# Node-table product rebuilt from split float32r operands: three-slot x buffers, a subtract on GpSimd, and a two-tile lag on TensorE

A Trainium2 kernel in raw Bass, reviewed for correctness before it was run.

## The reference

~~~python
import numpy as np
import jax
import jax.numpy as jnp
def _softmax(x, axis=-1):
    return jax.nn.softmax(x, axis=axis)
def _gelu(x):
    return jax.nn.gelu(x, approximate=True)
def _silu(x):
    return jax.nn.silu(x)
def _sigmoid(x):
    return jax.nn.sigmoid(x)
def _layernorm(x, axis=-1, eps=1e-05):
    m = jnp.mean(x, axis=axis, keepdims=True)
    v = jnp.var(x, axis=axis, keepdims=True)
    return (x - m) / jnp.sqrt(v + eps)
def _scatter_add(tgt, idx, src, axis=0):
    return tgt.at[idx].add(src)
def _segment_sum(src, seg, n):
    return jax.ops.segment_sum(src, seg, n)
kernel_name = 'mk_gnn_resnorm_d2_gnn_r16_c739b2'
def setup_inputs(seed: int=0):
    np.random.seed(seed)
    _w = jnp.asarray
    def _rec_inputs():
        import jax
        import jax.numpy as jnp
        _gk = jax.random.key(seed)
        x = -0.0006008 + 1.001 * jax.random.normal(jax.random.fold_in(_gk, 1), (6250, 256), jnp.float32)
        src = jax.random.randint(jax.random.fold_in(_gk, 2), (100000,), 0, 6250, jnp.int32)
        dst = jnp.minimum((6250 * jax.random.uniform(jax.random.fold_in(_gk, 3), (100000,)) ** 2.0).astype(jnp.int32), 99999)
        _o = jnp.argsort(dst, stable=True)
        src = src[_o]
        dst = dst[_o]
        edge_attr_64 = 0.000312547 + 1.00004 * jax.random.normal(jax.random.fold_in(_gk, 11), (100000, 64), jnp.float32)
        return (x, src, dst, edge_attr_64)
    x, src, dst, edge_attr_64 = _rec_inputs()
    def _L0_gnn_setup():
        import jax, jax.numpy as jnp
        import numpy as np
        N, E, H, DE = (625, 15625, 256, 64)
        EPS = 1e-05
        def _lin_init(k, fan_in, shape):
            s = 1.0 / np.sqrt(fan_in)
            return jax.random.uniform(k, shape, jnp.float32, -s, s)
        key = jax.random.key(seed)
        ks = jax.random.split(key, 12)
        x = jax.random.normal(ks[0], (N, H), jnp.float32)
        edge_index = jax.random.randint(ks[1], (2, E), 0, N)
        edge_attr = jax.random.normal(ks[2], (E, DE), jnp.float32)
        d_in = H + DE
        W1 = _lin_init(ks[3], d_in, (d_in, H))
        b1 = _lin_init(ks[4], d_in, (H,))
        W2 = _lin_init(ks[5], H, (H, H))
        b2 = _lin_init(ks[6], H, (H,))
        Wg = _lin_init(ks[7], d_in, (d_in, H))
        bg = _lin_init(ks[8], d_in, (H,))
        gamma = jnp.ones((H,), jnp.float32)
        beta = jnp.zeros((H,), jnp.float32)
        return {'x': x, 'edge_index': edge_index, 'edge_attr': edge_attr, 'W1': W1, 'b1': b1, 'W2': W2, 'b2': b2, 'Wg': Wg, 'bg': bg, 'gamma': gamma, 'beta': beta}
    _L0_gnn_all = _L0_gnn_setup()
    _L0_gnn_in = {k: v for k, v in _L0_gnn_all.items() if k in ('W1', 'b1', 'W2', 'b2', 'Wg', 'bg', 'gamma', 'beta')}
    del _L0_gnn_all
    def _L1_gnn_setup():
        import jax, jax.numpy as jnp
        import numpy as np
        N_NODES = 3125
        N_EDGES = 50000
        N_FEAT = 256
        N_CLASSES = 256
        K_HOPS = 2
        key = jax.random.key(seed)
        k1, k2, k3 = jax.random.split(key, 3)
        x = jax.random.normal(k1, (N_NODES, N_FEAT), dtype=jnp.float32)
        edge_index = jax.random.randint(k2, (2, N_EDGES), 0, N_NODES, dtype=jnp.int32)
        W = jax.random.normal(k3, (N_CLASSES, N_FEAT), dtype=jnp.float32) * 0.05
        b = jnp.zeros((N_CLASSES,), dtype=jnp.float32)
        return {'x': x, 'edge_index': edge_index, 'W': W, 'b': b}
    _L1_gnn_all = _L1_gnn_setup()
    _L1_gnn_in = {k: v for k, v in _L1_gnn_all.items() if k in ('W', 'b')}
    del _L1_gnn_all
    return {'x': x, 'src': src, 'dst': dst, 'edge_attr_64': edge_attr_64, 'L0_gnn_W1': _L0_gnn_in['W1'], 'L0_gnn_b1': _L0_gnn_in['b1'], 'L0_gnn_W2': _L0_gnn_in['W2'], 'L0_gnn_b2': _L0_gnn_in['b2'], 'L0_gnn_Wg': _L0_gnn_in['Wg'], 'L0_gnn_bg': _L0_gnn_in['bg'], 'L0_gnn_gamma': _L0_gnn_in['gamma'], 'L0_gnn_beta': _L0_gnn_in['beta'], 'L1_gnn_W': _L1_gnn_in['W'], 'L1_gnn_b': _L1_gnn_in['b']}
def reference(x, src, dst, edge_attr_64, L0_gnn_W1, L0_gnn_b1, L0_gnn_W2, L0_gnn_b2, L0_gnn_Wg, L0_gnn_bg, L0_gnn_gamma, L0_gnn_beta, L1_gnn_W, L1_gnn_b):
    import jax
    import jax.numpy as jnp
    def _L0_gnn_ref(x, edge_index, edge_attr, W1, b1, W2, b2, Wg, bg, gamma, beta):
        import jax, jax.numpy as jnp
        import numpy as np
        N, E, H, DE = (625, 15625, 256, 64)
        EPS = 1e-05
        def _lin_init(k, fan_in, shape):
            s = 1.0 / np.sqrt(fan_in)
            return jax.random.uniform(k, shape, jnp.float32, -s, s)
        src, dst = (edge_index[0], edge_index[1])
        ei = jnp.concatenate([x[src], edge_attr], axis=-1)
        core = jnp.maximum(ei @ W1 + b1, 0.0) @ W2 + b2
        gate = jax.nn.sigmoid(ei @ Wg + bg)
        msg = gate * core
        agg = jax.ops.segment_sum(msg, dst, num_segments=x.shape[0])
        out = agg + x
        mu = jnp.mean(out, axis=-1, keepdims=True)
        var = jnp.var(out, axis=-1, keepdims=True)
        out = (out - mu) * jax.lax.rsqrt(var + EPS) * gamma + beta
        return out
    def _L1_gnn_ref(x, edge_index, W, b):
        import jax, jax.numpy as jnp
        import numpy as np
        N_NODES = 3125
        N_EDGES = 50000
        N_FEAT = 256
        N_CLASSES = 256
        K_HOPS = 2
        n = x.shape[0]
        loop = jnp.arange(n, dtype=edge_index.dtype)
        row = jnp.concatenate([edge_index[0], loop])
        col = jnp.concatenate([edge_index[1], loop])
        deg = jax.ops.segment_sum(jnp.ones_like(col, dtype=x.dtype), col, num_segments=n)
        dinv = jnp.where(deg > 0, jax.lax.rsqrt(deg), jnp.zeros_like(deg))
        norm = dinv[row] * dinv[col]
        def hop(h, _):
            msg = h[row] * norm[:, None]
            h_new = jax.ops.segment_sum(msg, col, num_segments=n)
            return (h_new, None)
        h, _ = jax.lax.scan(hop, x, None, length=K_HOPS)
        logits = h @ W.T + b
        return jax.nn.log_softmax(logits, axis=1)
    edge_index = jnp.stack([src, dst])
    x = _layernorm(x + _L0_gnn_ref(x, edge_index, edge_attr_64, L0_gnn_W1, L0_gnn_b1, L0_gnn_W2, L0_gnn_b2, L0_gnn_Wg, L0_gnn_bg, L0_gnn_gamma, L0_gnn_beta), axis=-1)
    x = _layernorm(x + _L1_gnn_ref(x, edge_index, L1_gnn_W, L1_gnn_b), axis=-1)
    return x
_drawn_inputs = setup_inputs
def setup_inputs(seed=0):
    import zlib
    import numpy as np
    out = dict(_drawn_inputs(seed))
    spreads = {'L0_gnn_gamma': (1.0, 0.2), 'L0_gnn_beta': (0.0, 0.1), 'L1_gnn_b': (0.0, 0.1)}
    factors = {'L0_gnn_bg': 8.0}
    for name, (base, spread) in spreads.items():
        noise = np.random.default_rng([zlib.crc32(name.encode()), seed]).standard_normal(out[name].shape)
        drawn = base * np.exp(spread * noise) if base else spread * noise
        out[name] = jnp.asarray(drawn.astype(out[name].dtype))
    for name, factor in factors.items():
        out[name] = (out[name] * factor).astype(out[name].dtype)
    return out
~~~

## The kernel before

This version passed the check below.

Parts that the change does not touch are left out, as marked.

~~~python
import itertools
import math
from contextlib import ExitStack
import numpy as np
import concourse.bass as bass
import concourse.mybir as mybir
P = 128
GROUP = 512
TILES = 4
STEP = 2 * TILES
HOP_SLOTS = 4
HOT_TURNS = 4
HOP_STEP = HOP_SLOTS * TILES
CHUNK = 7
P_SLOTS = 4
EPS = 1e-5
DENSE = 124
BLOCKS = 4
SEGMENTS = 5
RUNS = ((0, 4, 9), (72, 2, 10), (144, 2, 14), (240, 2, 16), (288, 1, 14), (432, 1, 16))
CARRY_FROM = 72
SLACK = 6
RUN = 13
CODES = 5
PAIRED = 83
CODES_AHEAD = CODES - 2
STRIPS = 6
PLACES = 8
STEP_COST, SCATTER_COST, TENSOR_TURN, SCALAR_TURN = 21, 100, 650, 650
LAST_COST, LAST_TURN, STEPS_AHEAD, SPREAD_FROM = 130, 500, 110, 14
RING = 3
LOWER_AT, CARRIES = 3, 8
BASES = 4
UPPER = 2048.0
MARGIN = 2
# ... lines 36 to 40 left out
ALU = mybir.AluOpType
ACT = mybir.ActivationFunctionType
AX = mybir.AxisListType
# ... lines 44 to 134 left out
def gnn_kernel(nc, x, src, dst, edge_attr, W1, b1, W2, b2, Wg, bg, gamma, beta, Wl, bl, out):
    N, H = x.shape
    E, DE = edge_attr.shape
    KC = H // P
    H2 = 2 * H
    NG = -(-E // GROUP)
    R = NG // 2
    HR = NG // HOP_SLOTS
    NT = NG * TILES
    OVERLAP = NG * GROUP - E
    NB = -(-N // P)
    NC = NB // CHUNK
    TAIL = N - (NB - 1) * P
    HD = H + 1
    HP = H + 2
    assert KC * P == H and 2 * DE == P and NG % HOP_SLOTS == 0 and R <= P and OVERLAP < GROUP
    assert H2 == 512 and HR > 2 and NC * CHUNK == NB and NB <= P and TAIL % 2 == 0
    EDGE_ROWS = 96
    assert EDGE_ROWS < R - 1
    plan = Dense(N, E, NB)
    ND, NE, NA, NM = plan.tiles, plan.entries, plan.tile_entries, plan.blocks
    SHARED = plan.shared
    tile_entries = [plan.tile_entries_of(e) for e in range(NE)]
    entry_of = [e for e in range(NE) for _ in tile_entries[e]]
    DR = DENSE // 2
    SPARSE = NG - DENSE
    WIDEST = max(width for _, _, width in RUNS)
    PITCH = plan.span + WIDEST
# ... lines 163 to 166 left out
    p_table = nc.dram_tensor("p_table", (N, H2), F32, kind="Internal").ap()
    hop_table = [nc.dram_tensor(f"hop_table{k}", (N, H2), F16, kind="Internal").ap() for k in range(2)]
    x3_saved = nc.dram_tensor("x3_saved", (NB * P, H), F32, kind="Internal").ap()
    w_l_saved = nc.dram_tensor("w_l_saved", (P, KC * H), F32, kind="Internal").ap()
    counts_saved = nc.dram_tensor("counts_saved", (NM - BLOCKS, P, NB, P), F16, kind="Internal").ap()
    with ExitStack() as ctx:
        def sb(name, shape, dt=F32):
            return ctx.enter_context(nc.sbuf_tensor(name, shape, dt))
        def sem(name):
            return ctx.enter_context(nc.semaphore(name))
        banks = ctx.enter_context(nc.psum_tensor("banks", [P, 8, 512], F32))
        ARENA = 127296
# ... lines 179 to 183 left out
        EDGE_AT = 50176
        w_e_hi = at("w_e_hi", EDGE_AT, [P, H2], F32R)
        w_e_lo = at("w_e_lo", EDGE_AT + 2048, [P, H2], F32R)
        w_2_hi = at("w_2_hi", EDGE_AT + 4096, [P, KC, H], F32R)
        w_2_lo = at("w_2_lo", EDGE_AT + 6144, [P, KC, H], F32R)
        bias_in = at("bias_in", EDGE_AT + 8192, [P, H2])
        bias_core = at("bias_core", 111232, [P, H])
        ea = at("ea", EDGE_AT + 12288, [P, 2, TILES, DE])
        ea_turned_sb = at("ea_turned_sb", EDGE_AT + 14336, [P, 2, GROUP], F32R)
        gate = [at("gate0", EDGE_AT + 18432, [P, TILES, H]), at("gate1", 107136, [P, TILES, H])]
        x_turned_sb = at("x_turned_sb", EDGE_AT + 22528, [P, 2, KC, P])
        HIDDEN_HI_AT = ((75264, 77312), (EDGE_AT + 22528, EDGE_AT + 8192))
        HIDDEN_LO_AT = ((79360, 81408), (EDGE_AT + 10240, 99968))
        hidden_hi, hidden_lo = ([[at(f"{name}{s}{k}", places[s][k], [P, GROUP], F32R) for k in range(KC)] for s in range(2)]
                                for name, places in (("hidden_hi", HIDDEN_HI_AT), ("hidden_lo", HIDDEN_LO_AT)))
        room = at("room", 83456, [P, STEP * HP])
        msg_lo = at("msg_lo", 83456, [P, STEP, H], F32R)
        msg_hi = at("msg_hi", 91712, [P, STEP, HP], F32R)
        p_t = at("p_t", 91712, [P, P_SLOTS, H2])
        wide_i = at("wide_i", 91712, [P, NB * WIDEST], I32)
        ROW = 4 * ND
        def scratch(name, k, dt=F32):
            return at(name, 75264 + k * ROW if k < 3 else 99904 + (k - 3) * ROW, [P, ND], dt)
        src_i, low_i, high_i = (scratch(n, k, I32) for k, n in enumerate(("src_i", "low_i", "high_i")))
        dst_c, high_c, min_c, span_c, dense_a = (scratch(n, k + 3) for k, n in enumerate(
            ("dst_c", "high_c", "min_c", "span_c", "dense_a")))
        dense_b, dense_v, dense_n = (scratch(n, k) for k, n in enumerate(("dense_b", "dense_v", "dense_n")))
        assert 75264 + 3 * ROW <= 83456 and 91712 + 4 * NB * WIDEST <= 99904
        parts = at("parts", 0, [P, NB, H2], F16)
        counts = at("counts", EDGE_AT, [P, NB, PITCH], F16)
        ring = at("ring", EDGE_AT, [P, RING, NB, P], F16)
        LAST_AT, LAST_CODES = EDGE_AT + RING * NB * P * 2, 104608
        x3_rows = at("x3_rows", LAST_AT, [P, 2, CHUNK, H])
        x3_late = at("x3_late", 0, [P, CHUNK, H])
        h_turned_sb = at("h_turned_sb", LAST_AT + 14336, [P, 2, KC, P])
        w_l_turned = at("w_l_turned", LAST_CODES, [P, KC, H])
        bias_l = at("bias_l", LAST_CODES + 2048, [P, H])
        logit_rows_t = at("logit_rows", LAST_CODES + 3072, [P, 4, H])
# ... lines 222 to 224 left out
        (last_scale, last_mean, last_less, last_shift, less_top, sums, lse) = (
            at(n, 115072 + 224 * k, [P, NB]) for k, n in enumerate(
                ("last_scale", "last_mean", "last_less", "last_shift", "less_top", "sums", "lse")))
        NODE_AT, CODES_AT, CODE_ROOM = 102016, 102784, 1824
        assert 91712 + STEP * HP * 4 <= 99968 and NODE_AT + 608 + 8 * CHUNK <= CODES_AT and KC == 2
        assert EDGE_AT + NB * PITCH * 2 <= NODE_AT and LAST_AT + 16384 <= CODES_AT + 1568
        codes_at = [CODES_AT + CODE_ROOM * n for n in range(CODES)]
# ... lines 232 to 292 left out
        eps = sb("eps", [P, 1])
        gathered = sb("gathered", [P, 2, TILES, H2])
        start_room = gathered[:, :, :, :].rearrange("p s j n -> p (s j n)")
        w_e = start_room[:, 0:H2]
        w_l = start_room[:, H2:H2 + KC * H].rearrange("p (k n) -> p k n", k=KC)
        w_2 = start_room[:, 2 * H2:3 * H2].rearrange("p (k n) -> p k n", k=KC)
        w_l_store = start_room[:, 3 * H2:3 * H2 + KC * H]
        hop_rows = start_room.bitcast(F16).rearrange("p (s j n) -> p s j n", s=HOP_SLOTS, j=TILES)
        NODE_PIECES, OWN_ROWS = 6 * CHUNK + 27, 3
        NODE_END = NODE_PIECES * NC + 2 * OWN_ROWS
# ... lines 303 to 305 left out
        guess = at("guess", NODE_AT + 544, [P, 2, CHUNK])
        term = at("term", NODE_AT + 608, [P, 2, CHUNK])
        deviation = at("deviation", 106880, [P, 2, 2, CHUNK])
        shift = at("shift", 106880 + 128, [P, 2, CHUNK])
        w_x = room[:, 0:KC * H2].rearrange("p (k n) -> p k n", k=KC)
        msg = room[:, 0:STEP * H].rearrange("p (u n) -> p u n", u=STEP)
        names = """rows_loaded bias_loaded wx_loaded setup_loaded consts_ready iota_made agg_cleared rows_made tables_turned
        tables_copied w_turned weights_copied w_split base_spread base_turned fits_known pool_masked self_dve
        dense_turned dense_copied min_spread min_turned beta_added
        xa_turned xa_ready p_product p_ready banks_opened
        ea_turned ea_upper ea_ready hidden_product hidden_upper hidden_ready
        gate_product gate_seeded gate_ready core_seeded core_done msg_ready msg_upper msg_split0 msg_split1 hot_ready scattered agg_added
        slow_hot slow_scattered slow_added
        node_work node_rows node_scaled counts_cleared w_l_stored final_loaded
        slow_begun part_free
        codes_ready column_cleared built strip_ready evac_done column_added
        far_signed far_free far_ready far_spread far_hot far_gathered far_copied
        h_turned h_ready logits_done logit_rows logit_top expd y_added y_stats y_moments lse_ready
        y_deviation y_shift y_ready_act y_ready_dve""".split()
        S = {n: sem(n) for n in names}
# ... lines 326 to 343 left out
        EARLY_LOADS, BIAS_LOADS, SETUP_LOADS, FINAL_LOADS = 2, 2, 9, 2
        FIRST_TILES, PREPARED_FROM = 2, 2
        TABLES_AT = 8
        DENSE_AT, BASES_AT, W_AT = TABLES_AT + 3, TABLES_AT + 4, TABLES_AT + 5
        KEPT, BACK = 1, 2
# ... lines 349 to 371 left out
        HOP_PAIRS = (2 * PAIRED - DENSE) // 2
# ... lines 373 to 403 left out
        EARLY = NC - 3
# ... lines 405 to 422 left out
        MIXED = (NM - 1) // CHUNK
        MIXED_FIRST, MIXED_END, LATEST = CHUNK * MIXED, CHUNK * (MIXED + 1), CHUNK * (NC - 1)
# ... lines 425 to 428 left out
        PIECES = len(turn_over)
        LEAD = 5
        assert MIXED_FIRST < NM - 2 and NM < MIXED_END and complete[MIXED] > DENSE >= complete[MIXED - 1]
        LAST = [2, 3, 0, 4, 1, 5, NC - 1]
        assert sorted(LAST) == list(range(NC)) and LAST[-1] == NC - 1
        KEPT_BLOCKS = NM - BLOCKS
# ... lines 435 to 510 left out
        def product_of(e, first):
            width, of = plan.unit(e)[2], plan.banks_of(e)
            if len(of) == 1:
                return banks[:, of[0], first * NB:width * NB].rearrange("p (w b) -> p b w", b=NB)
            assert first == 0
            return banks[:, of[0]:of[0] + 2, 0:width // 2 * NB].rearrange("p h (w b) -> p b h w", b=NB)
        def in_blocks_of(e, first, width):
            rows = counts[:, :, ds(first, width)]
            return rows if len(plan.banks_of(e)) == 1 else rows.rearrange("p b (h w) -> p b h w", h=2)
        def added(e):
            return min(e, SHARED)
        @block.sync
        def _(sp):
# ... lines 524 to 533 left out
            for rows, index in ((dst_rows, dst), (src_rows, src)):
                load_rows(rows[0:EDGE_ROWS, :, :], index[0:main].rearrange("(r s e) -> r s e", s=2, e=GROUP))
                load_rows(rows[EDGE_ROWS:R - 1, :, :], index[main:full].rearrange("(r s e) -> r s e", s=2, e=GROUP))
                load_rows(rows[R - 1:R, 0, :], index[full:full + GROUP].rearrange("(r e) -> r e", r=1))
                load_rows(rows[R - 1:R, 1, :], index[E - GROUP:E].rearrange("(r e) -> r e", r=1))
            for c in range(1, NC - 1):
                load_x(c)
            sp.wait_ge(S["agg_cleared"], 1)
            load_x(NC - 1)
            sp.wait_ge(S["weights_copied"], 3)
            sp.dma_start(w_l_saved, w_l_store).then_inc(S["w_l_stored"], 16)
            sp.wait_ge(S["fits_known"], 1)
            sp.wait_ge(S["agg_cleared"], 2)
            def load_rows_again(c):
                for rows, parts_of, tiles in chunk_pieces(c):
                    sp.dma_start(x3[parts_of, tiles, :], by_block(x, rows)).then_inc(S[f"x3_moved{c}"], 16)
            def load_ea(i, s):
                g = 2 * i + s
                wait_count(sp, S["ea_turned"], g - 1)
# ... lines 553 to 653 left out
            for j in range(RING):
                sp.wait_ge(S[f"counts_back{j}"], 16 * len(range(j, KEPT_BLOCKS, RING)))
            for q in range(loaded, NC):
                load_x3(q)
            for s in range(2):
                sp.wait_ge(S[f"y_stored{s}"], 16 * sum(chunk_copies(LAST[q]) for q in range(s, NC, 2)))
        @block.gpsimd
        def _(pool):
            nc.gpsimd.memset(agg[:, NB - 1, :], 0.0).then_inc(S["agg_cleared"], 1)
            nc.gpsimd.memset(ident[:, :], 0.0).then_inc(S["iota_made"], 1)
            nc.gpsimd.iota(iota_i, pattern=[[1, P]], base=0, channel_multiplier=0).then_inc(S["iota_made"], 1)
            nc.gpsimd.iota(block_i, pattern=[[-P, NB]], base=0, channel_multiplier=0).then_inc(S["iota_made"], 1)
            nc.gpsimd.iota(place_i[:, :], pattern=[[1, 1]], base=0, channel_multiplier=1).then_inc(S["iota_made"], 1)
            nc.gpsimd.iota(wide_i, pattern=[[1, NB * WIDEST]], base=0, channel_multiplier=0).then_inc(
                S["iota_made"], 1)
            pool.wait_ge(S["iota_made"], 5)
            nc.gpsimd.affine_select(out=ident[:, :], in_=ident[:, :], compare_op=ALU.not_equal, fill=1.0, base=0,
                                    pattern=[[-1, P]], channel_multiplier=1).then_inc(S["consts_ready"], 1)
            nc.gpsimd.memset(ones[:, :], 1.0).then_inc(S["consts_ready"], 1)
            nc.gpsimd.memset(eps[:, :], EPS).then_inc(S["consts_ready"], 1)
            nc.gpsimd.memset(x3[:, NB - 1, :], 0.0).then_inc(S["agg_cleared"], 1)
            nc.gpsimd.memset(agg[:, NB, :], 0.0).then_inc(S["agg_cleared"], 1)
            nc.gpsimd.memset(agg[:, 0:NB - 1, H:HP], 0.0).then_inc(S["agg_cleared"], 1)
            pool.wait_ge(S["rows_made"], 1)
            if OVERLAP:
                for table in (1, 2):
                    rows = index_rows[0:R, table, 1, :]
                    nc.gpsimd.affine_select(
                        out=rows, in_=rows, compare_op=ALU.is_ge, fill=-1.0, base=(R - 1) * 2 * GROUP - OVERLAP,
                        pattern=[[1, GROUP]], channel_multiplier=-2 * GROUP).then_inc(S["pool_masked"], 1)
            def gather(table, rows, slots, first, done, free, g):
                n = g - first
                for semaphore, each in free:
                    wait_count(pool, S[semaphore], each * (n - slots + 1))
                for j in range(TILES):
                    c = TILES * g + j
                    pool.indirect_dma_start(
                        out=rows[:, n % slots, j, :], out_offset=None, in_=table[:, :],
                        in_offset=bass.IndirectOffsetOnAxis(ap=src_t[:, c:c + 1], axis=0),
                    ).then_inc(S[f"{done}{n % slots}"], 16)
            def add_beta(t):
                if t % CHUNK == 0:
                    pool.wait_ge(S[f"x3_moved{t // CHUNK}"], 16 * chunk_copies(t // CHUNK))
                nc.gpsimd.tensor_tensor(x3[:, t, :], x3[:, t, :], beta_all, ALU.add).then_inc(S["beta_added"], 1)
            pool.wait_ge(S["setup_loaded"], 16 * SETUP_LOADS)
            pool.wait_ge(S["tables_copied"], 1)
            pool.wait_ge(S["w_split"], 2)
            pool.wait_ge(S["w_l_stored"], 16)
            for n in range(P_SLOTS):
                pool.wait_ge(S[f"p_stored{n}"], 16 * -(-(NB - n) // P_SLOTS))
            for g in range(NG):
                gather(p_table, gathered, 2, 0, "p_gathered", (("hidden_product", KC), ("gate_seeded", 2)), g)
                if g in beta_at:
                    add_beta(beta_at.index(g))
            pool.wait_ge(S["hop_stored0"], 16 * all_copies)
            for g in range(DENSE, NG):
                gather(hop_table[0], hop_rows, HOP_SLOTS, DENSE, "h0_gathered", (("h0_scattered", 1),), g)
            pool.wait_ge(S["hop_stored1"], 16 * all_turned)
            for g in range(DENSE, NG):
                gather(hop_table[1], hop_rows, HOP_SLOTS, DENSE, "h1_gathered", (("h1_scattered", 1),), g)
        @block.tensor
        def _(pe):
            pe.wait_ge(S["consts_ready"], 2)
            def turn_x(t):
                if t < CHUNK:
                    if t in (0, FIRST_TILES):
                        pe.wait_ge(S["x_loaded0"], 16 * 2)
                elif t % CHUNK == 0:
                    pe.wait_ge(S[f"x_loaded{t // CHUNK}"], 16 * chunk_copies(t // CHUNK))
                    if t // CHUNK == NC - 1:
                        pe.wait_ge(S["agg_cleared"], 1)
                wait_count(pe, S["xa_ready"], t - 1)
                for k in range(KC):
                    last = nc.tensor.transpose(banks[:, t % 2, k * P:(k + 1) * P],
                                               agg[:, t, k * P:(k + 1) * P], ident[:, :])
                last.then_inc(S["xa_turned"], 1)
            def product_x(t):
                pe.wait_ge(S["xa_ready"], t + 1)
                wait_count(pe, S["p_ready"], t - 1)
                for k in range(KC):
                    last = nc.tensor.matmul(banks[:, 2 + t % 2, :], x_turned_sb[:, t % 2, k, :], w_x[:, k, :],
                                            start=k == 0, stop=k == KC - 1)
                last.then_inc(S["p_product"], 1)
            def turn_table(table):
                if table == 0:
                    pe.wait_ge(S["rows_made"], 1)
                    if OVERLAP:
                        pe.wait_ge(S["pool_masked"], 2)
                wait_count(pe, S["tables_copied"], table)
                for s in range(2):
                    for j in range(TILES):
# ... lines 745 to 766 left out
                last.then_inc(S["min_turned"], 1)
            def turn_w():
                pe.wait_ge(S["setup_loaded"], 16 * SETUP_LOADS)
                for o in range(KC):
                    for k in range(KC):
                        at = (k * KC + o) * P
                        last = nc.tensor.transpose(banks[:, 5, at:at + P], w_l[:, o, k * P:(k + 1) * P], ident[:, :])
                last.then_inc(S["w_turned"], 1)
            pe.wait_ge(S["wx_loaded"], 16 * EARLY_LOADS)
            for t in range(NB + 1):
                if t < NB:
                    turn_x(t)
                if TABLES_AT <= t < TABLES_AT + 3:
                    turn_table(t - TABLES_AT)
                if t == DENSE_AT:
                    turn_dense()
                if t == BASES_AT:
                    spread_bases()
                if t == W_AT:
                    turn_w()
                if t >= 1:
                    product_x(t - 1)
            pe.wait_ge(S["p_ready"], NB)
            pe.wait_ge(S["weights_copied"], 3)
            pe.wait_ge(S["tables_copied"], 3)
            pe.wait_ge(S["dense_copied"], 2)
            pe.wait_ge(S["fits_known"], 1)
            pe.wait_ge(S["w_split"], 2)
            for bank in range(2, 6):
                last = nc.tensor.matmul(banks[:, bank, :], w_e_hi[:, 0:P], w_e_hi[:, :], start=True, stop=True)
            last.then_inc(S["banks_opened"], 1)
            def turn_ea(turn, s, g):
                pe.wait_ge(S[f"ea_loaded{s}"], 16 * (turn + 1))
                wait_count(pe, S["ea_ready"], g)
                for j in range(TILES // 2):
                    last = nc.tensor.transpose(banks[:, 7, j * P:(j + 1) * P],
                                               ea[:, s, 2 * j:2 * j + 2, :].rearrange("p b d -> p (b d)"), ident[:, :])
                last.then_inc(S["ea_turned"], 1)
            def hidden_product(turn, s, g):
                pe.wait_ge(S["ea_ready"], g + 1)
                pe.wait_ge(S[f"p_gathered{s}"], 16 * TILES * (turn + 1))
                for k in range(KC):
                    columns = slice(k * P, (k + 1) * P)
                    wait_count(pe, S["hidden_ready"], 2 * g + k - 1)
# ... lines 811 to 816 left out
            def gate_product(turn, s, g):
                for half in range(2):
                    pe.wait_ge(S["gate_seeded"], 2 * g + half + 1)
                    for j in range(2 * half, 2 * half + 2):
                        to, lhs = banks[:, 2 + half, j % 2 * H:(j % 2 + 1) * H], ea_turned_sb[:, s, turned_at(j)]
                        nc.tensor.matmul(to, lhs, w_e_hi[:, H:H2], start=False, stop=False, skip_group_check=True)
                        last = nc.tensor.matmul(to, lhs, w_e_lo[:, H:H2], start=False, stop=True, skip_group_check=True)
                    last.then_inc(S["gate_product"], 1)
            def core_product(turn, s, g):
                pe.wait_ge(S["hidden_ready"], KC * (g + 1))
                for half in range(2):
                    pe.wait_ge(S["core_seeded"], 2 * g + half + 1)
# ... lines 829 to 893 left out
            with pe.If(in_order):
                edge_steps(scatter, False)
                pe.wait_ge(S["hidden_ready"], KC * NG)
                pe.wait_ge(S["gate_ready"], 2 * NG)
            with pe.Else():
# ... lines 899 to 1067 left out
        def _(act):
            def load(to, of, done):
                act.dma_start(to, of).then_inc(S[done], 16)
            for n, w in enumerate((W1, Wg)):
                cols = slice(n * H, (n + 1) * H)
                load(w_x[:, :, cols], w[0:H, :].rearrange("(k p) n -> p k n", p=P), "wx_loaded")
            load(bias_in[:, 0:H], b1.partition_broadcast(P), "bias_loaded")
            load(bias_in[:, H:H2], bg.partition_broadcast(P), "bias_loaded")
            for n, w in enumerate((W1, Wg)):
                cols = slice(n * H, (n + 1) * H)
                load(w_e[0:DE, cols], w[H:H + DE, :], "setup_loaded")
                load(w_e[DE:P, cols], w[H:H + DE, :], "setup_loaded")
            load(w_2, W2.rearrange("(k p) n -> p k n", p=P), "setup_loaded")
            load(w_l[:, :, :], Wl.rearrange("(k p) n -> p k n", p=P), "setup_loaded")
            load(bias_core, b2.partition_broadcast(P), "setup_loaded")
            for to, of in ((gamma_all, gamma), (beta_all, beta)):
                load(to, of.partition_broadcast(P), "setup_loaded")
            def copy_x(t):
                act.wait_ge(S["xa_turned"], t + 1)
                wait_count(act, S["p_product"], t - 1)
                nc.scalar.copy(x_turned_sb[:, t % 2, :, :].rearrange("p k n -> p (k n)"),
                               banks[:, t % 2, 0:H]).then_inc(S["xa_ready"], 1)
            def store_p(t):
                act.wait_ge(S["p_ready"], t + 1)
                count = P if t < NB - 1 else TAIL
                act.dma_start(p_table[P * t:P * t + count, :], p_t[0:count, t % P_SLOTS, :]).then_inc(
                    S[f"p_stored{t % P_SLOTS}"], 16)
            def copy_table(n):
                act.wait_ge(S["tables_turned"], n + 1)
                by_tile = (src_t, lo_t, dst_t)[n][:, :].rearrange("p (i s j) -> p i s j", s=2, j=TILES)
                for s in range(2):
                    last = nc.scalar.copy(by_tile[:, :, s, :],
                                          banks[:, 6 + s, 0:TILES * R].rearrange("p (j i) -> p i j", j=TILES))
                last.then_inc(S["tables_copied"], 1)
# ... lines 1102 to 1105 left out
            def copy_dense():
                act.wait_ge(S["dense_turned"], 1)
                nc.scalar.copy(in_order_of_edges(dst_c), by_edge(7))
                nc.scalar.copy(in_order_of_edges(src_i), by_edge(6)).then_inc(S["dense_copied"], 1)
            def copy_minima():
                act.wait_ge(S["min_turned"], 1)
                nc.scalar.copy(in_order_of_edges(min_c), by_edge(6))
                nc.scalar.copy(in_order_of_edges(span_c[0:1, :]), by_edge(7)[0:1, :, :]).then_inc(S["dense_copied"], 1)
            def copy_w():
                act.wait_ge(S["w_turned"], 1)
                nc.scalar.copy(w_l_store, banks[:, 5, :]).then_inc(S["weights_copied"], 1)
            def upper_weights():
                act.wait_ge(S["setup_loaded"], 16 * SETUP_LOADS)
                nc.scalar.copy(w_e_hi[:, :], w_e[:, :]).then_inc(S["weights_copied"], 1)
                nc.scalar.copy(w_2_hi[:, :, :], w_2).then_inc(S["weights_copied"], 1)
            for t in range(NB + 2):
                if t < NB:
                    copy_x(t)
                if t == TABLES_AT - 1:
                    upper_weights()
                if TABLES_AT <= t < TABLES_AT + 3:
                    copy_table(t - TABLES_AT)
                if t == DENSE_AT:
                    copy_dense()
                if t == BASES_AT:
# ... lines 1131 to 1135 left out
            def upper_ea(turn, s, g):
                act.wait_ge(S["ea_turned"], g + 1)
                wait_count(act, S["gate_product"], 2 * (g - 1))
                for rows, columns, _ in raw_halves:
                    nc.scalar.copy(ea_turned_sb[rows, s, columns], banks[rows, 7, 0:2 * P]).then_inc(S["ea_upper"], 1)
            def upper_hidden(k):
                def stage(turn, s, g):
# ... lines 1143 to 1147 left out
            def upper_msg(half):
                def stage(turn, s, g):
                    act.wait_ge(S["msg_ready"], 2 * g + half + 1)
                    nc.scalar.copy(msg_of(msg_hi, s, half), msg_of(msg, s, half)).then_inc(S["msg_upper"], 1)
                return stage
            def seed_core(half):
                def stage(turn, s, g):
                    wait_count(act, S["msg_ready"], 2 * g + half - 1)
                    nc.scalar.copy(banks[:, 4 + half, :].rearrange("p (j n) -> p j n", j=2),
                                   bias_core.unsqueeze(1).to_broadcast([P, 2, H])).then_inc(S["core_seeded"], 1)
                return stage
# ... lines 1159 to 1165 left out
            def seed_gate(turn, s, g):
                act.wait_ge(S[f"p_gathered{s}"], 16 * TILES * (turn + 1))
                for half in range(2):
                    wait_count(act, S["gate_ready"], 2 * g + half - 1)
                    nc.scalar.copy(banks[:, 2 + half, :].rearrange("p (j n) -> p j n", j=2),
                                   gathered[:, s, 2 * half:2 * half + 2, H:H2]).then_inc(S["gate_seeded"], 1)
            def normed_row(c, j):
                act.wait_ge(S["node_work"], NODE_PIECES * (c + 1))
# ... lines 1174 to 1231 left out
            def evacuate(e):
# ... lines 1233 to 1237 left out
                if shared:
                    wait_count(act, S["column_added"], e - STRIPS + 1)
                    nc.scalar.copy(strips[:, e % STRIPS, :], banks[:, plan.banks_of(e)[0], 0:NB]).then_inc(
                        S["strip_ready"], 1)
                wait_count(act, S["evac_done"], e)
                if e == SHARED:
                    act.wait_ge(S["column_added"], SHARED)
                if k:
# ... lines 1246 to 1248 left out
                    for j in range(kept, plan.touches(e) + 1):
                        act.wait_ge(S[f"counts_kept{j}"], 16 * k)
                nc.scalar.copy(in_blocks_of(e, coming.pop(0) + shared, width - shared), product_of(e, int(shared))).then_inc(
                    S["evac_done"], 1)
            def copy_h(n):
# ... lines 1254 to 1283 left out
            def hops():
# ... lines 1285 to 1290 left out
                for half in range(last_half):
# ... lines 1292 to 1295 left out
                    at_chunk(store_y, half, 7, 2 * SPARSE + 3)
            act.wait_ge(S["banks_opened"], 1)
            act.wait_ge(S["fits_known"], 1)
            act.wait_ge(S["consts_ready"], 3)
# ... lines 1300 to 1319 left out
        def _(dve):
# ... lines 1321 to 1364 left out
            def bias_p(t):
                dve.wait_ge(S["p_product"], t + 1)
                wait_count(dve, S[f"p_stored{t % P_SLOTS}"], 16 * (t // P_SLOTS))
                nc.vector.tensor_tensor(p_t[:, t % P_SLOTS, :], banks[:, 2 + t % 2, :], bias_in[:, :],
                                        ALU.add).then_inc(S["p_ready"], 1)
            def split_sources():
                dve.wait_ge(S["dense_copied"], 1)
# ... lines 1372 to 1473 left out
            def decide():
# ... lines 1475 to 1481 left out
                for k in range(SEGMENTS):
                    for e, end, firsts in plan.pieces(k):
                        nc.vector.tensor_scalar(some[:, e:end], expected[:, firsts], plan.span * float(k), 0.0, ALU.subtract,
                                                ALU.max)
                then(nc.vector.tensor_scalar(outside, agrees, -1.0, 1.0, ALU.mult, ALU.add))
# ... lines 1487 to 1507 left out
                by_pair = base_lo.rearrange("p s r -> p r s")
                nc.vector.tensor_single_scalar(first_row[:, :].rearrange("p (r s) -> p r s", s=2), by_pair, place[:, 0:1],
                                               ALU.is_le)
                then(nc.vector.tensor_single_scalar(next_row[:, :].rearrange("p (r s) -> p r s", s=2), by_pair,
                                                    place[:, 0:1], ALU.is_gt))
                nc.vector.tensor_single_scalar(first_of_hop[:, :], first_row[:, DENSE:NG], 1.0 / UPPER, ALU.mult)
                nc.vector.tensor_single_scalar(next_of_hop[:, :], next_row[:, DENSE:NG], 1.0 / UPPER, ALU.mult)
                yield
            def lower_weights():
                dve.wait_ge(S["weights_copied"], 1)
                nc.vector.tensor_tensor(w_e_lo[:, :], w_e[:, :], w_e_hi[:, :].bitcast(F32), ALU.subtract).then_inc(
                    S["w_split"], 1)
                yield
                dve.wait_ge(S["weights_copied"], 2)
                nc.vector.tensor_tensor(w_2_lo[:, :, :], w_2, w_2_hi[:, :, :].bitcast(F32), ALU.subtract).then_inc(
                    S["w_split"], 1)
                yield
            def preparation():
                yield from index_tables()
                yield from lower_weights()
                while tile_now[0] <= DENSE_AT:
                    yield
                yield from split_sources()
# ... lines 1531 to 1533 left out
                yield from check_positions()
                yield from check_spans()
                yield from check_steps()
                yield from prepare_codes()
                for k in range(SEGMENTS):
                    yield from code_segment(k)
                yield from finish_codes()
                yield from mark_covered()
                yield from decide()
            dve.wait_ge(S["bias_loaded"], 16 * BIAS_LOADS)
            prepared, tile_now = preparation(), [0]
            for t in range(NB):
                tile_now[0] = t
                if t >= PREPARED_FROM:
                    next(prepared, None)
                bias_p(t)
            for _ in prepared:
                pass
            for s in range(P_SLOTS):
                dve.wait_ge(S[f"p_stored{s}"], 16 * -(-(NB - s) // P_SLOTS))
            dve.wait_ge(S["p_product"], NB)
            dve.wait_ge(S["agg_cleared"], 4)
            nc.vector.tensor_copy(msg_hi[:, :, H:HP], ones[:, 0:2 * STEP].rearrange("p (u n) -> p u n", u=STEP))
            def lower_ea(turn, s, g):
                for half, (rows, columns, others) in enumerate(raw_halves):
                    dve.wait_ge(S["ea_upper"], 2 * g + half + 1)
                    last = nc.vector.tensor_tensor(ea_turned_sb[others, s, columns], banks[rows, 7, 0:2 * P],
                                                   ea_turned_sb[rows, s, columns].bitcast(F32), ALU.subtract)
                last.then_inc(S["ea_ready"], 1)
            def lower_hidden(k):
                def stage(turn, s, g):
                    dve.wait_ge(S["hidden_upper"], 2 * g + k + 1)
                    nc.vector.scalar_tensor_tensor(out=hidden_lo[s][k], in0=banks[:, k, :], scalar=0.0,
                                                   in1=hidden_hi[s][k].bitcast(F32), op0=ALU.max,
                                                   op1=ALU.subtract).then_inc(S["hidden_ready"], 1)
                return stage
            def message(half):
# ... lines 1571 to 1578 left out
            def lower_msg(half):
                def stage(turn, s, g):
                    dve.wait_ge(S["msg_upper"], 2 * g + half + 1)
                    nc.vector.tensor_tensor(msg_of(msg_lo, s, half), msg_of(msg, s, half),
                                            msg_of(msg_hi, s, half).bitcast(F32),
                                            ALU.subtract).then_inc(S[f"msg_split{half}"], 1)
                return stage
            def one_hot(turn, s, g):
# ... lines 1587 to 1650 left out
            def node_piece(c, q):
                L = CHUNK
# ... lines 1653 to 1711 left out
            def lower_rows(k, uppers, tiles):
                dve.wait_ge(S[f"h{k}_part_upper"], uppers)
                nc.vector.scalar_tensor_tensor(out=parts[:, tiles, H:H2], in0=agg[:, tiles, 0:H], scalar=UPPER,
                                               in1=parts[:, tiles, 0:H], op0=ALU.mult, op1=ALU.subtract).then_inc(
                    S[f"h{k}_part_ready"], tiles.stop - tiles.start)
            def lower_chunk(c):
# ... lines 1718 to 1753 left out
            def make_codes(a):
# ... lines 1755 to 1759 left out
                n = plan.tile(a)
# ... lines 1761 to 2028 left out
_INS = ["x", "src", "dst", "edge_attr_64", "L0_gnn_W1", "L0_gnn_b1", "L0_gnn_W2", "L0_gnn_b2", "L0_gnn_Wg",
        "L0_gnn_bg", "L0_gnn_gamma", "L0_gnn_beta", "L1_gnn_W", "L1_gnn_b"]
def kernel(**inputs):
# ... lines 2032 to 2035 left out
    for name in _INS:
        a = np.ascontiguousarray(inputs[name])
        arrays[f"in_{name}"] = a
        args.append(nc.dram_tensor(f"in_{name}", a.shape, mybir.dt.from_np(a.dtype), kind="ExternalInput").ap())
    out = nc.dram_tensor("out", inputs["x"].shape, F32, kind="ExternalOutput").ap()
# ... lines 2041 to 2044 left out
~~~

## The change

The opening product of x with the node rows of W1 and Wg stops using fp32 matmuls. Both operands are split into a rounded float32r part and a remainder, and three float32r products per K-chunk are accumulated. ScalarE copies each transposed tile out of PSUM twice, as `x_hi` and as `x_raw`, GpSimd forms `x_lo`, and TensorE runs the product two tiles behind the transposes. The new buffers reuse space of the later edge phase, and the weight remainder is written in place over `w_x`.

~~~diff
--- before.py
+++ after.py
@@ -190,9 +190,14 @@
         bias_core = at("bias_core", 111232, [P, H])
         ea = at("ea", EDGE_AT + 12288, [P, 2, TILES, DE])
         ea_turned_sb = at("ea_turned_sb", EDGE_AT + 14336, [P, 2, GROUP], F32R)
         gate = [at("gate0", EDGE_AT + 18432, [P, TILES, H]), at("gate1", 107136, [P, TILES, H])]
-        x_turned_sb = at("x_turned_sb", EDGE_AT + 22528, [P, 2, KC, P])
+        X_SLOTS = 3
+        x_hi = at("x_hi", EDGE_AT + 18432, [P, X_SLOTS, KC, P], F32R)
+        x_lo = at("x_lo", EDGE_AT + 14336, [P, X_SLOTS, KC, P], F32R)
+        x_raw = at("x_raw", EDGE_AT + 10240, [P, X_SLOTS, KC * P])
+        w_x_hi = at("w_x_hi", 83456 + 4096, [P, KC, H2], F32R)
+        w_x_lo = at("w_x_lo", 83456, [P, KC, H2], F32R)
         HIDDEN_HI_AT = ((75264, 77312), (EDGE_AT + 22528, EDGE_AT + 8192))
         HIDDEN_LO_AT = ((79360, 81408), (EDGE_AT + 10240, 99968))
         hidden_hi, hidden_lo = ([[at(f"{name}{s}{k}", places[s][k], [P, GROUP], F32R) for k in range(KC)] for s in range(2)]
                                 for name, places in (("hidden_hi", HIDDEN_HI_AT), ("hidden_lo", HIDDEN_LO_AT)))
@@ -311,9 +316,9 @@
         msg = room[:, 0:STEP * H].rearrange("p (u n) -> p u n", u=STEP)
         names = """rows_loaded bias_loaded wx_loaded setup_loaded consts_ready iota_made agg_cleared rows_made tables_turned
         tables_copied w_turned weights_copied w_split base_spread base_turned fits_known pool_masked self_dve
         dense_turned dense_copied min_spread min_turned beta_added
-        xa_turned xa_ready p_product p_ready banks_opened
+        xa_turned xa_upper xa_ready p_product p_ready banks_opened
         ea_turned ea_upper ea_ready hidden_product hidden_upper hidden_ready
         gate_product gate_seeded gate_ready core_seeded core_done msg_ready msg_upper msg_split0 msg_split1 hot_ready scattered agg_added
         slow_hot slow_scattered slow_added
         node_work node_rows node_scaled counts_cleared w_l_stored final_loaded
@@ -539,9 +544,9 @@
             for c in range(1, NC - 1):
                 load_x(c)
             sp.wait_ge(S["agg_cleared"], 1)
             load_x(NC - 1)
-            sp.wait_ge(S["weights_copied"], 3)
+            sp.wait_ge(S["weights_copied"], 4)
             sp.dma_start(w_l_saved, w_l_store).then_inc(S["w_l_stored"], 16)
             sp.wait_ge(S["fits_known"], 1)
             sp.wait_ge(S["agg_cleared"], 2)
             def load_rows_again(c):
@@ -673,15 +678,24 @@
             nc.gpsimd.memset(eps[:, :], EPS).then_inc(S["consts_ready"], 1)
             nc.gpsimd.memset(x3[:, NB - 1, :], 0.0).then_inc(S["agg_cleared"], 1)
             nc.gpsimd.memset(agg[:, NB, :], 0.0).then_inc(S["agg_cleared"], 1)
             nc.gpsimd.memset(agg[:, 0:NB - 1, H:HP], 0.0).then_inc(S["agg_cleared"], 1)
+            def lower_x(t):
+                pool.wait_ge(S["xa_upper"], t + 1)
+                nc.gpsimd.tensor_tensor(x_lo[:, t % X_SLOTS, :, :].rearrange("p k n -> p (k n)"), x_raw[:, t % X_SLOTS, :],
+                                        x_hi[:, t % X_SLOTS, :, :].rearrange("p k n -> p (k n)").bitcast(F32),
+                                        ALU.subtract).then_inc(S["xa_ready"], 1)
+            for t in range(TABLES_AT):
+                lower_x(t)
             pool.wait_ge(S["rows_made"], 1)
             if OVERLAP:
                 for table in (1, 2):
                     rows = index_rows[0:R, table, 1, :]
                     nc.gpsimd.affine_select(
                         out=rows, in_=rows, compare_op=ALU.is_ge, fill=-1.0, base=(R - 1) * 2 * GROUP - OVERLAP,
                         pattern=[[1, GROUP]], channel_multiplier=-2 * GROUP).then_inc(S["pool_masked"], 1)
+            for t in range(TABLES_AT, NB):
+                lower_x(t)
             def gather(table, rows, slots, first, done, free, g):
                 n = g - first
                 for semaphore, each in free:
                     wait_count(pool, S[semaphore], each * (n - slots + 1))
@@ -696,9 +710,9 @@
                     pool.wait_ge(S[f"x3_moved{t // CHUNK}"], 16 * chunk_copies(t // CHUNK))
                 nc.gpsimd.tensor_tensor(x3[:, t, :], x3[:, t, :], beta_all, ALU.add).then_inc(S["beta_added"], 1)
             pool.wait_ge(S["setup_loaded"], 16 * SETUP_LOADS)
             pool.wait_ge(S["tables_copied"], 1)
-            pool.wait_ge(S["w_split"], 2)
+            pool.wait_ge(S["w_split"], 3)
             pool.wait_ge(S["w_l_stored"], 16)
             for n in range(P_SLOTS):
                 pool.wait_ge(S[f"p_stored{n}"], 16 * -(-(NB - n) // P_SLOTS))
             for g in range(NG):
@@ -721,19 +735,22 @@
                 elif t % CHUNK == 0:
                     pe.wait_ge(S[f"x_loaded{t // CHUNK}"], 16 * chunk_copies(t // CHUNK))
                     if t // CHUNK == NC - 1:
                         pe.wait_ge(S["agg_cleared"], 1)
-                wait_count(pe, S["xa_ready"], t - 1)
+                wait_count(pe, S["xa_upper"], t - 1)
                 for k in range(KC):
                     last = nc.tensor.transpose(banks[:, t % 2, k * P:(k + 1) * P],
                                                agg[:, t, k * P:(k + 1) * P], ident[:, :])
                 last.then_inc(S["xa_turned"], 1)
             def product_x(t):
                 pe.wait_ge(S["xa_ready"], t + 1)
                 wait_count(pe, S["p_ready"], t - 1)
-                for k in range(KC):
-                    last = nc.tensor.matmul(banks[:, 2 + t % 2, :], x_turned_sb[:, t % 2, k, :], w_x[:, k, :],
-                                            start=k == 0, stop=k == KC - 1)
+                if t == 0:
+                    pe.wait_ge(S["w_split"], 1)
+                products = [(a[:, t % X_SLOTS, k, :], b[:, k, :]) for k in range(KC)
+                            for a, b in ((x_hi, w_x_hi), (x_hi, w_x_lo), (x_lo, w_x_hi))]
+                for n, (lhs, rhs) in enumerate(products):
+                    last = nc.tensor.matmul(banks[:, 2 + t % 2, :], lhs, rhs, start=n == 0, stop=n == len(products) - 1)
                 last.then_inc(S["p_product"], 1)
             def turn_table(table):
                 if table == 0:
                     pe.wait_ge(S["rows_made"], 1)
@@ -772,9 +789,9 @@
                         at = (k * KC + o) * P
                         last = nc.tensor.transpose(banks[:, 5, at:at + P], w_l[:, o, k * P:(k + 1) * P], ident[:, :])
                 last.then_inc(S["w_turned"], 1)
             pe.wait_ge(S["wx_loaded"], 16 * EARLY_LOADS)
-            for t in range(NB + 1):
+            for t in range(NB + 2):
                 if t < NB:
                     turn_x(t)
                 if TABLES_AT <= t < TABLES_AT + 3:
                     turn_table(t - TABLES_AT)
@@ -783,16 +800,16 @@
                 if t == BASES_AT:
                     spread_bases()
                 if t == W_AT:
                     turn_w()
-                if t >= 1:
-                    product_x(t - 1)
+                if t >= 2:
+                    product_x(t - 2)
             pe.wait_ge(S["p_ready"], NB)
-            pe.wait_ge(S["weights_copied"], 3)
+            pe.wait_ge(S["weights_copied"], 4)
             pe.wait_ge(S["tables_copied"], 3)
             pe.wait_ge(S["dense_copied"], 2)
             pe.wait_ge(S["fits_known"], 1)
-            pe.wait_ge(S["w_split"], 2)
+            pe.wait_ge(S["w_split"], 3)
             for bank in range(2, 6):
                 last = nc.tensor.matmul(banks[:, bank, :], w_e_hi[:, 0:P], w_e_hi[:, :], start=True, stop=True)
             last.then_inc(S["banks_opened"], 1)
             def turn_ea(turn, s, g):
@@ -1083,11 +1100,11 @@
             for to, of in ((gamma_all, gamma), (beta_all, beta)):
                 load(to, of.partition_broadcast(P), "setup_loaded")
             def copy_x(t):
                 act.wait_ge(S["xa_turned"], t + 1)
-                wait_count(act, S["p_product"], t - 1)
-                nc.scalar.copy(x_turned_sb[:, t % 2, :, :].rearrange("p k n -> p (k n)"),
-                               banks[:, t % 2, 0:H]).then_inc(S["xa_ready"], 1)
+                wait_count(act, S["p_product"], t - X_SLOTS + 1)
+                nc.scalar.copy(x_hi[:, t % X_SLOTS, :, :].rearrange("p k n -> p (k n)"), banks[:, t % 2, 0:H])
+                nc.scalar.copy(x_raw[:, t % X_SLOTS, :], banks[:, t % 2, 0:H]).then_inc(S["xa_upper"], 1)
             def store_p(t):
                 act.wait_ge(S["p_ready"], t + 1)
                 count = P if t < NB - 1 else TAIL
                 act.dma_start(p_table[P * t:P * t + count, :], p_t[0:count, t % P_SLOTS, :]).then_inc(
@@ -1117,8 +1134,10 @@
             def upper_weights():
                 act.wait_ge(S["setup_loaded"], 16 * SETUP_LOADS)
                 nc.scalar.copy(w_e_hi[:, :], w_e[:, :]).then_inc(S["weights_copied"], 1)
                 nc.scalar.copy(w_2_hi[:, :, :], w_2).then_inc(S["weights_copied"], 1)
+            act.wait_ge(S["wx_loaded"], 16 * EARLY_LOADS)
+            nc.scalar.copy(w_x_hi[:, :, :], w_x).then_inc(S["weights_copied"], 1)
             for t in range(NB + 2):
                 if t < NB:
                     copy_x(t)
                 if t == TABLES_AT - 1:
@@ -1513,13 +1532,13 @@
                 nc.vector.tensor_single_scalar(first_of_hop[:, :], first_row[:, DENSE:NG], 1.0 / UPPER, ALU.mult)
                 nc.vector.tensor_single_scalar(next_of_hop[:, :], next_row[:, DENSE:NG], 1.0 / UPPER, ALU.mult)
                 yield
             def lower_weights():
-                dve.wait_ge(S["weights_copied"], 1)
+                dve.wait_ge(S["weights_copied"], 2)
                 nc.vector.tensor_tensor(w_e_lo[:, :], w_e[:, :], w_e_hi[:, :].bitcast(F32), ALU.subtract).then_inc(
                     S["w_split"], 1)
                 yield
-                dve.wait_ge(S["weights_copied"], 2)
+                dve.wait_ge(S["weights_copied"], 3)
                 nc.vector.tensor_tensor(w_2_lo[:, :, :], w_2, w_2_hi[:, :, :].bitcast(F32), ALU.subtract).then_inc(
                     S["w_split"], 1)
                 yield
             def preparation():
@@ -1539,8 +1558,10 @@
                     yield from code_segment(k)
                 yield from finish_codes()
                 yield from mark_covered()
                 yield from decide()
+            dve.wait_ge(S["weights_copied"], 1)
+            nc.vector.tensor_tensor(w_x_lo[:, :, :], w_x, w_x_hi[:, :, :].bitcast(F32), ALU.subtract).then_inc(S["w_split"], 1)
             dve.wait_ge(S["bias_loaded"], 16 * BIAS_LOADS)
             prepared, tile_now = preparation(), [0]
             for t in range(NB):
                 tile_now[0] = t
~~~

## The check

The check is the build for the chip, then a run in the instruction-level simulator with its race detector on. The run must end, and the outputs must be finite and agree with the reference within bounds. The ways it can end:

A. it passes
B. a data race: two accesses to the same memory (SBUF, PSUM or DRAM) that nothing orders, a PSUM bank conflict among them
C. a semaphore race: a wait that different increments can meet, or an increment or clear that is not ordered with a wait and can change what the wait sees
D. deadlock or hang: instructions wait on each other for ever, whether the build finds the cycle, the simulator stops, or the run times out
E. NaN or inf turns up in an output or on the way
F. wrong values: finite, but they differ from the reference by more than the check allows
G. a read of memory that was never written or still holds another tile's data, or an access out of bounds
H. the build refuses the kernel: no space, an operand or instruction that the hardware rules do not allow, or a check of the builder such as low-precision accumulation
I. the chip stops the program with an error

## The review, before the run

**PSUM and the x ring.**
- Banks 0/1: `turn_x(t)` waits `xa_upper >= t-1`. That increment sits on the second ScalarE copy of tile t-2, so both reads are over. The first copy has no increment of its own, but `copy_dense` already relies on the same in-order pattern.
- `x_hi` and `x_raw`: `copy_x(t)` waits `p_product >= t-2`, which means product t-3 has finished. With three slots this is exact.
- `x_lo`: GpSimd waits `xa_upper >= t+1`, which carries the same guarantee. TensorE waits `xa_ready >= t+1`, incremented only by GpSimd.
- Banks 2/3 keep `p_ready >= t-1`. The loop `range(NB + 2)` reaches product 48.

**Weights.**
- `w_x` occupies 83456..87552 and `w_x_hi` 87552..91648, below `p_t` at 91712.
- `w_x_lo` overwrites `w_x` elementwise, after `weights_copied >= 1`. TensorE waits `w_split >= 1` before its first product.
- `weights_copied` counts w_x, w_e, w_2, w_l as 1 to 4. `w_split` counts w_x, w_e, w_2 as 1 to 3. Every visible wait was renumbered to match.

**Deadlock.**
- GpSimd runs `lower_x` 0..7, then waits `rows_made`. Tile 7 needs only product 4, which TensorE issues in iteration 6.
- At iteration 8, `turn_table(0)` now precedes product 6, where before it preceded product 7. VectorE can therefore take preparation steps only at t=2..6, five instead of six, before `rows_made` must have come. `index_tables` is not shown, so a cycle is possible but needs exactly the sixth step.

**Dtypes and numerics.** The only new dtype use is GpSimd writing F32R, where VectorE already does so. Dropping lo×lo matches the existing `core_product`. The two-input subtract on GpSimd is legal here and touches only SBUF.

**Overlays on edge buffers.**
- `x_lo` (EDGE_AT+14336..17408) lies on `ea_turned_sb`. `x_hi` (+18432..21504) lies on `gate0`. Their later writers follow TensorE's `p_ready >= NB`, so both are safe.
- `x_raw` spans +10240..13312. Slots 0 and 1 lie on `hidden_lo[1][0]`, which is also written only in the edge phase.
- Slot 2 is +12288..13312. `ea` starts at +12288 with 4·64·4 = 1024 bytes per slot, so slot 2 is exactly `ea[:, 0]`.

**Least trusted place: `x_raw` slot 2 against the first `load_ea`.** `ea` is written by a DMA from the sync queue, not by an engine behind the product phase.
- The visible waits before it are `agg_cleared >= 1`, `weights_copied >= 4`, `fits_known >= 1` and `agg_cleared >= 2`. `load_ea` adds only `ea_turned >= g-1`, which is nothing for g=0.
- None of these names `p_product`, `xa_ready` or `p_ready`. The old layout needed no such wait, because `x_turned_sb` at +22528 did not touch `ea`.
- `fits_known` appears to come from VectorE's preparation generator, apparently in `decide()`. One step runs per tile from t=2, interleaved with `bias_p`.
- A step at tile T proves only that products 0..T-1 are done. The last slot-2 tile is 47, so `fits_known` would have to come at t=48 or in the final drain.
- From t=12 on there are 37 steps for about a dozen routines, five of them code segments. `decide` shows long stretches without a yield. An earlier finish looks likely.
- In that case the DMA into `ea[:, 0]` is unordered with ScalarE's writes of `x_raw[:, 2]` and GpSimd's reads of it. The race detector would report that before any wrong value is compared.
- Placing `x_raw` at +21504..24576 would have avoided `ea`.

What could rescue it is a hidden wait in the sync stream, or a preparation longer than 46 steps. Other hidden preparation scratch under the new overlays would fail in the same way.

Chances: A 0.32, B 0.43, C 0.02, D 0.11, E 0.01, F 0.04, G 0.02, H 0.04, I 0.01.

Forecast: B

## The result

The version failed with a data race.

~~~text
RaceCondition: Single-core race (core 0)
WRITE(ea_56) without proper synchronization with prior op READ(x_raw_62) which is Pool instruction #67, but this WRITE is only synchronized with Pool instructions through #66. The current op is SDMA packets on HWDGE queue of SP (qSPDynamicHW) engines 0,1,2,3,4,5,6,7,8,9,10,11,12,13,14,15 (#18 on engine 0).
Prior Instruction I-1000 :  PL TensorTensor wait:S[xa_upper]>=48 out=[dt.float32r@x_lo_61_set+512:[[768, 128], [1, 256]]] in=[dt.float32@x_raw_62_set+512:[[768, 128], [1, 256]], dt.float32@x_hi_60_set+512:[[768, 128], [1, 256]]] op=AluOpType.subtract  update:S[xa_ready]++1
Current Instruction I-172 :  SP DMACopy out=[dt.float32@ea_56_set:[[512, 128], [1, 256]]] in=[dt.float32@in_edge_attr_64_set:[[256, 128], [1, 256]]] queue=qSPDynamicHW mode=Copy oob_is_err=True cce_op=AluOpType.bypass single_packet=False ant_dge_precooked=True  update:S[ea_loaded0]+=16
~~~

## The repair

A later version passed the same check. Against the failing version:

~~~diff
--- before.py
+++ after.py
@@ -188,19 +188,19 @@
         w_2_lo = at("w_2_lo", EDGE_AT + 6144, [P, KC, H], F32R)
         bias_in = at("bias_in", EDGE_AT + 8192, [P, H2])
         bias_core = at("bias_core", 111232, [P, H])
         ea = at("ea", EDGE_AT + 12288, [P, 2, TILES, DE])
         ea_turned_sb = at("ea_turned_sb", EDGE_AT + 14336, [P, 2, GROUP], F32R)
         gate = [at("gate0", EDGE_AT + 18432, [P, TILES, H]), at("gate1", 107136, [P, TILES, H])]
         X_SLOTS = 3
         x_hi = at("x_hi", EDGE_AT + 18432, [P, X_SLOTS, KC, P], F32R)
         x_lo = at("x_lo", EDGE_AT + 14336, [P, X_SLOTS, KC, P], F32R)
-        x_raw = at("x_raw", EDGE_AT + 10240, [P, X_SLOTS, KC * P])
+        x_raw = at("x_raw", EDGE_AT + 21504, [P, X_SLOTS, KC * P])
         w_x_hi = at("w_x_hi", 83456 + 4096, [P, KC, H2], F32R)
         w_x_lo = at("w_x_lo", 83456, [P, KC, H2], F32R)
         HIDDEN_HI_AT = ((75264, 77312), (EDGE_AT + 22528, EDGE_AT + 8192))
         HIDDEN_LO_AT = ((79360, 81408), (EDGE_AT + 10240, 99968))
         hidden_hi, hidden_lo = ([[at(f"{name}{s}{k}", places[s][k], [P, GROUP], F32R) for k in range(KC)] for s in range(2)]
                                 for name, places in (("hidden_hi", HIDDEN_HI_AT), ("hidden_lo", HIDDEN_LO_AT)))
         room = at("room", 83456, [P, STEP * HP])
         msg_lo = at("msg_lo", 83456, [P, STEP, H], F32R)
         msg_hi = at("msg_hi", 91712, [P, STEP, HP], F32R)
~~~

## Why

**The fault.** Two declarations share bytes:
- `x_raw = at("x_raw", EDGE_AT + 10240, [P, X_SLOTS, KC * P])`. A slot is 256 fp32, or 1024 bytes per partition. Slot 2 therefore covers EDGE_AT+12288 to +13312.
- `ea = at("ea", EDGE_AT + 12288, [P, 2, TILES, DE])`. A slot is 4·64·4 = 1024 bytes. `ea[:, 0]` is exactly the same range.

The tool's operands match this. `x_raw_62_set+512` with a row step of 768 is slot 2 of three. `ea_56_set` with 256 of 512 elements per row is slot 0, and the DMA raises `ea_loaded0`.

**The instruction.** The Pool subtract waits `xa_upper>=48`. `lower_x(t)` waits `t + 1`, so this is tile 47, and 47 % 3 = 2. NB is 49, so tile 47 is the last user of slot 2.

**Why nothing orders them.** In the sync stream, the visible waits ahead of the first `load_ea` are `agg_cleared` 1, `weights_copied` 4, `fits_known` 1 and `agg_cleared` 2. The part of `load_ea` that is shown waits only on `ea_turned`, with a count of g - 1, which asks nothing for group 0. No visible wait there names `xa_ready`, `p_product` or `p_ready`. The wait `pe.wait_ge(S["p_ready"], NB)` holds TensorE, not a load on the sync queue.

The DMA was ordered after Pool #66 but not #67. `lower_x(46)` comes straight before `lower_x(47)` in the Pool stream, so #66 is very likely tile 46. That fits `fits_known` being raised by a preparation step in VectorE's trip 47:
- The step runs before `bias_p(47)` and after `bias_p(46)`.
- It therefore knows that product 46 is done, and so that `lower_x(46)` is done, but not that `lower_x(47)` is.

The line that raises `fits_known` is left out, so this placement is inferred.

**Before the change.** `x_turned_sb` lay at EDGE_AT+22528 to +24576, clear of `ea`. The load was free to start before the last products without harm. The change moved a buffer of the opening phase under the destination of that prefetch.

**The repair.** It is one line: `x_raw` moves to EDGE_AT+21504.
- Three slots now cover +21504 to +24576. They start where `x_hi` ends and stop where the old `x_turned_sb` stopped.
- Of the edge-phase buffers shown, they lie on the last 1024 bytes of `gate0` and on `hidden_hi[1][0]`.
- Both are edge-phase buffers. Their inputs come from TensorE products issued after `p_ready >= NB`. ScalarE also waits `banks_opened`, which TensorE raises after that same wait.
- `p_ready` reaches NB only after all products, and each product waits for its `lower_x`. So every read of `x_raw` is ordered ahead of the writes to these two.

This removes the shared bytes, so it cures the fault and does not merely silence the detector. Within this check, the passing run also clears the other changed lines: the renumbered `weights_copied` and `w_split` waits, the two-tile lag, the in-place `w_x_lo`, and the overlays of `x_hi` and `x_lo`.

A wait in the sync stream for `xa_ready` to reach NB before the first `load_ea` should also order the pair, at the cost of a later load (not run).

**Not settled.** The tool stops at one pair. Whether ScalarE's write of tile 47 into `x_raw` was also unordered with the DMA is not shown. Neither is whether any value came out wrong.

## On a chip

It could do harm on a chip. The overview page of the Trainium skill calls unsynchronised concurrent access to the same memory a real hazard, and by the code the load could replace `x_raw` under the subtract of tile 47, spoiling rows of `p_table`. The missing order was apparently one tile, so timing may usually hide it; no chip run is shown.

## The review in hindsight

The review was right. The deciding step was to work out each `x_raw` slot in bytes, find "slot 2 is exactly `ea[:, 0]`", and then notice that "`ea` is written by a DMA from the sync queue, not by an engine behind the product phase". It then listed the sync stream's waits and found none on the x chain. The placement it offered, "+21504..24576", is the one the repair uses.

Its threshold was also exact: `fits_known` "would have to come at t=48 or in the final drain". The looser part was the guess from "about a dozen routines" that an earlier finish was likely. It apparently held, but the tool's "through #66" suggests the order fell short by only one tile, so the margin was thin. The firm ground was that no visible wait named the buffer's readers; whether they were ordered all the same hung on the length of the preparation.

The possible cycle at `turn_table(0)` did not occur.

## What to carry to other kernels

When a change moves or enlarges a hand-placed buffer, compute the byte range of each slot and list every other name on those bytes, with the engine or queue that writes it next. A prefetch DMA deserves the closest look, because it is held by the waits in its own issuing stream, which need not include the phase boundary the compute engines observe. A wait on a related event that usually comes late does not by itself order a buffer's last reader: here it appears to have covered all but the last user of the slot. Moving the buffer onto bytes whose next writers already wait for the whole phase cured the race with no new semaphore.
